# A change to a kernel

A Trainium2 kernel in Tile. Each change is traced through the code before it is run; then its result is given, and at the end why.

## The inputs

The reference program's inputs, by name, type and shape:

~~~text
x: float32 [4, 512, 256]
ctx_1024: float32 [4, 1024, 256]
mask_BxSxS2_bf1: bool [4, 512, 1024]
L0_xattn_w_sim: float32 [768]
L0_xattn_b_sim: float32 [1]
L0_xattn_W_qv: float32 [1024, 256]
L0_xattn_b_qv: float32 [256]
L0_ffn_gate_w: float32 [12, 256]
L0_ffn_expert_bias: float32 [12]
L0_ffn_w1: float32 [8, 512, 256]
L0_ffn_w2: float32 [8, 256, 512]
L1_xattn_Wq: float32 [256, 256]
L1_xattn_Wkv: float32 [256, 512]
L1_xattn_Wo: float32 [256, 256]
L1_ffn_Wg: float32 [256, 8]
L1_ffn_alpha: float32 [8]
L1_ffn_ln_w: float32 [8, 256]
L1_ffn_ln_b: float32 [8, 256]
L1_ffn_fc1_w: float32 [8, 256, 1024]
L1_ffn_fc1_b: float32 [8, 1024]
L1_ffn_fc2_w: float32 [8, 1024, 256]
L1_ffn_fc2_b: float32 [8, 256]
~~~

## The kernel

This version passes the check below.

~~~python
from contextlib import ExitStack
import concourse.bass as bass
import concourse.tile as tile
from concourse import mybir
from concourse.masks import make_identity, make_upper_triangular
from concourse._compat import with_exitstack
F32 = mybir.dt.float32
BF16 = mybir.dt.bfloat16
I32 = mybir.dt.int32
U8 = mybir.dt.uint8
AF = mybir.ActivationFunctionType
ALU = mybir.AluOpType
AX = mybir.AxisListType
PSUM = bass.MemoryType.PSUM
P = 128
NB = 4
S = 512
NT = S // P
M = 1024
NJ = M // P
D = 256
NC = D // P
NH = 4
HD = 64
EX = 8
ET0 = 12
FF0 = 512
FF1 = 1024
EPS = 1e-5
REGION = NB * S
ROW = D + 2
TILES = NB * S * 2 // P + EX - 1
RING = 3
W1ROW = NC * FF1 + 2 * NC + FF1 // P
ATT_SCALE = 0.125
MASKED = 3.0e38
LEAST = -1.0e38
TAKEN = -3.0e38
GROUPS = ((28, 32), (35, 37))
@with_exitstack
def two_layers(ctx: ExitStack, tc: tile.TileContext, io, out):
    nc = tc.nc
    const = ctx.enter_context(tc.tile_pool(name="const", bufs=1))
    res = ctx.enter_context(tc.tile_pool(name="res", bufs=1))
    k8 = ctx.enter_context(tc.tile_pool(name="k8", bufs=6))
    big = ctx.enter_context(tc.tile_pool(name="big", bufs=2))
    k4 = ctx.enter_context(tc.tile_pool(name="k4", bufs=12))
    sm = ctx.enter_context(tc.tile_pool(name="sm", bufs=4))
    ps_s = ctx.enter_context(tc.tile_pool(name="ps_s", bufs=2, space=PSUM))
    ps_t = ctx.enter_context(tc.tile_pool(name="ps_t", bufs=2, space=PSUM))
    ps_m = ctx.enter_context(tc.tile_pool(name="ps_m", bufs=2, space=PSUM))
    dram = ctx.enter_context(tc.tile_pool(name="dram", bufs=1, space=bass.MemoryType.DRAM))
    def t8(shape, name, dt=F32):
        return k8.tile(shape, dt, tag="k8", name=name)
    def t4(shape, name, dt=F32):
        return k4.tile(shape, dt, tag="k4", name=name)
    def tbig(name):
        return big.tile([P, NJ, S], F32, tag="big", name=name)
    def tsmall(shape, tag, dt=F32):
        return sm.tile(shape, dt, tag=tag, name=tag, bufs=2 if tag[:3] in ("rt_", "tp_", "tt_") else None)
    def score_ps(name):
        return ps_s.tile([P, 2, 512], F32, tag="s", name=name)
    def tr_ps(name):
        return ps_t.tile([P, 512], F32, tag="t", name=name)
    def mm_ps(name):
        return ps_m.tile([P, 512], F32, tag="m", name=name)
    ident = const.tile([P, P], F32, tag="ident", name="ident")
    make_identity(nc, ident)
    ones = const.tile([P, P], F32, tag="ones", name="ones")
    nc.gpsimd.memset(ones, 1.0)
    eps = const.tile([P, 1], F32, tag="eps", name="eps")
    nc.gpsimd.memset(eps, EPS)
    desc_i = const.tile([P, ET0], I32, tag="desc_i", name="desc_i")
    nc.gpsimd.iota(desc_i, [[-1, ET0]], base=ET0, channel_multiplier=0)
    desc = const.tile([P, ET0], F32, tag="desc", name="desc")
    nc.gpsimd.tensor_copy(desc, desc_i)
    before = const.tile([P, P], F32, tag="before", name="before")
    make_upper_triangular(nc, before, 1.0, diag=False)
    token_i = const.tile([P, NB * NT + 1], I32, tag="token_i", name="token_i")
    nc.gpsimd.iota(token_i, [[P, NB * NT + 1]], base=0, channel_multiplier=1)
    token = const.tile([P, NB * NT + 1], F32, tag="token", name="token")
    nc.gpsimd.tensor_copy(token, token_i)
    spare = token[:, NB * NT : NB * NT + 1]
    spare_neg = const.tile([P, 1], F32, tag="spare_neg", name="spare_neg")
    nc.gpsimd.tensor_scalar(spare_neg, spare, -1.0, None, ALU.mult)
    base_i = const.tile([P, ET0], I32, tag="base_i", name="base_i")
    nc.gpsimd.iota(base_i, [[REGION, ET0]], base=0, channel_multiplier=0)
    base = const.tile([P, ET0], F32, tag="base", name="base")
    nc.gpsimd.tensor_copy(base, base_i)
    tile_i = const.tile([P, TILES], I32, tag="tile_i", name="tile_i")
    nc.gpsimd.iota(tile_i, [[1, TILES]], base=0, channel_multiplier=0)
    tile_f = const.tile([P, TILES], F32, tag="tile_f", name="tile_f")
    nc.gpsimd.tensor_copy(tile_f, tile_i)
    rows = dram.tile([EX * REGION, ROW], F32, tag="rows", name="rows")
    acc = dram.tile([NB * S + P, D], F32, tag="acc", name="acc")
    ys = dram.tile([2 * NB * S, D], F32, tag="ys", name="ys")
    zeros = t4([P, ROW], "zeros")
    nc.gpsimd.memset(zeros, 0.0)
    nc.gpsimd.dma_start(out=acc[NB * S :, :], in_=zeros[:, 0:D])
    def after(a, b, why):
        info = mybir.DependencyInfo(mybir.DependencyClass.Sync, mybir.DependencyReason.DATA)
        tc.add_manual_dep(a.ins, b.ins.name, info, reason=why)
    def small(name, shape, src):
        t = const.tile(shape, F32, tag=name, name=name)
        nc.scalar.dma_start(out=t, in_=src)
        return t
    x = []
    ctxT = []
    ctxn = {}
    def load_ctxn(b):
        t = t8([P, NJ, D], f"ctxn_{b}")
        nc.sync.dma_start(out=t, in_=io["ctx"][b].rearrange("(j p) d -> p j d", p=P))
        ctxn[b] = t
    for b in range(NB):
        t = res.tile([P, NT, D], F32, tag=f"x{b}", name=f"x_{b}")
        nc.sync.dma_start(out=t, in_=io["x"][b].rearrange("(t p) d -> p t d", p=P))
        x.append(t)
        if b == 0:
            wsim = small("wsim", [P, 3, NC], io["w_sim"])
            bsim = small("bsim", [P, 1], io["b_sim"].partition_broadcast(P))
        t = res.tile([P, NC, M], F32, tag=f"ctxT{b}", name=f"ctxT_{b}")
        last_load = nc.sync.dma_start(out=t, in_=io["ctxT"][b].rearrange("(c p) m -> p c m", p=P))
        ctxT.append(t)
        if b == 0:
            load_ctxn(0)
            wqv = t8([P, 8, D], "wqv")
            nc.sync.dma_start(out=wqv, in_=io["W_qv"].rearrange("(k p) d -> p k d", p=P))
    bqv = small("bqv", [P, D], io["b_qv"].partition_broadcast(P))
    wsim_row = small("wsim_row", [P, D], io["w_sim_row"].partition_broadcast(P))
    gate_w = small("gate_w", [P, NC, ET0], io["gate_wT"].rearrange("(c p) e -> p c e", p=P))
    gate_b = small("gate_b", [ET0, 1], io["expert_bias"])
    wg = small("wg", [P, NC, EX], io["Wg"].rearrange("(c p) e -> p c e", p=P))
    alpha = small("alpha", [P, EX], io["alpha"].partition_broadcast(P))
    fc2b = small("fc2b", [EX, D], io["fc2_b"])
    wq = small("wq", [P, NC, D], io["Wq"].rearrange("(c p) n -> p c n", p=P))
    wkv = small("wkv", [P, NC, 2 * D], io["Wkv"].rearrange("(c p) n -> p c n", p=P))
    wo = small("wo", [P, NC, D], io["Wo"].rearrange("(c p) n -> p c n", p=P))
    fills = []
    for e in range(EX):
        i = nc.gpsimd.dma_start(
            out=rows[e * REGION : (e + 1) * REGION, :].rearrange("(p k) r -> p k r", p=P),
            in_=zeros.unsqueeze(1).to_broadcast([P, REGION // P, ROW]),
        )
        after(i, last_load, "the first loads go before")
        fills.append(i)
    ys_fill = nc.gpsimd.dma_start(
        out=ys[:, :].rearrange("(p k) d -> p k d", p=P),
        in_=zeros[:, 0:D].unsqueeze(1).to_broadcast([P, 2 * NB * S // P, D]),
    )
    after(ys_fill, last_load, "the first loads go before")
    def layernorm(src, name):
        st = tsmall([P, NT, 6], "ln_st")
        mv = tsmall([P, NT, 2], "ln_mv")
        for t in range(NT):
            nc.vector.bn_stats(out=st[:, t, :], in_=src[:, t, :])
            nc.vector.bn_aggr(out=mv[:, t, :], in_=st[:, t, :])
        sd = tsmall([P, NT], "ln_sd")
        nc.scalar.activation(sd, mv[:, :, 1], AF.Sqrt, bias=eps)
        rs = tsmall([P, NT], "ln_rs")
        nc.vector.reciprocal(rs, sd)
        dst = t4([P, NT, D], name)
        for t in range(NT):
            nc.vector.tensor_scalar(
                dst[:, t, :], src[:, t, :], mv[:, t, 0:1], rs[:, t : t + 1], ALU.subtract, ALU.mult
            )
        return dst
    def transposed(src, name):
        for c in range(NC):
            pt = tr_ps(f"{name}_{c}")
            for t in range(NT):
                nc.tensor.transpose(pt[:, bass.ts(t, P)], src[:, t, bass.ts(c, P)], ident)
            yield c, pt
    def to_sbuf(dst, src, name):
        for c, pt in transposed(src, name):
            if c % 2 == 0:
                nc.vector.tensor_copy(dst[:, c, :], pt)
            else:
                nc.scalar.copy(dst[:, c, :], pt)
        return dst
    def softmax_exp(dst, src, scale, negmax):
        tot = tsmall([P, 1], "sx_tot")
        nc.scalar.activation(dst, src, AF.Exp, bias=negmax, scale=scale, accum_out=tot)
        rt = tsmall([P, 1], "sx_rt")
        nc.vector.reciprocal(rt, tot)
        nc.vector.tensor_scalar(dst, dst, rt, None, ALU.mult)
    def turn_probs(dst, p, t, name):
        for g in range(2):
            pt = tr_ps(f"{name}_{g}")
            for j in range(4):
                nc.tensor.transpose(pt[:, bass.ts(j, P)], p[:, bass.ts(4 * g + j, P)], ident)
            d = dst[:, 4 * g : 4 * g + 4, bass.ts(t, P)]
            s = pt.rearrange("p (j n) -> p j n", n=P)
            if g == 0:
                nc.vector.tensor_copy(d, s)
            else:
                nc.scalar.copy(d, s)
    def sim_prep(b):
        xn = layernorm(x[b], f"xn0_{b}")
        eT = t4([P, NC, S], f"eT_{b}")
        qT = t4([P, NC, S], f"q0T_{b}")
        for c, pt in transposed(xn, f"eTp_{b}"):
            nc.vector.tensor_copy(eT[:, c, :], pt)
            nc.vector.tensor_scalar(
                qT[:, c, :], eT[:, c, :], wsim[:, 2, c : c + 1], wsim[:, 1, c : c + 1], ALU.mult, ALU.add
            )
        negmax = tsmall([P, NT], "s0_negmax")
        r = tsmall([P, NT], "s0_r")
        for t in range(NT):
            junk = t4([P, D], f"junk_{b}_{t}")
            nc.vector.tensor_tensor_reduce(
                junk, xn[:, t, :], wsim_row, 1.0, 0.0, ALU.mult, ALU.add, r[:, t : t + 1]
            )
        nc.gpsimd.tensor_tensor(x[b], x[b], bqv.unsqueeze(1).to_broadcast([P, NT, D]), ALU.add)
        return dict(b=b, xn=xn, eT=eT, qT=qT, negmax=negmax, r=r)
    def sim_scores(st, t):
        b = st["b"]
        sp = score_ps(f"s0_{b}_{t}")
        for c in range(NC):
            for h in range(2):
                nc.tensor.matmul(
                    sp[:, h, :], st["qT"][:, c, bass.ts(t, P)], ctxT[b][:, c, bass.ts(h, 512)],
                    start=(c == 0), stop=(c == NC - 1),
                )
        spf = sp.rearrange("p h n -> p (h n)")
        nm = st["negmax"][:, t : t + 1]
        nc.vector.tensor_reduce(nm, spf, AX.X, ALU.max, negate=True)
        p = t4([P, M], f"p0_{b}_{t}")
        softmax_exp(p, spf, 1.0, nm)
        return p
    def sim_finish(st):
        b, xn, eT, aT = st["b"], st["xn"], st["eT"], st["aT"]
        mx = tsmall([P, NT], "b0_mx")
        nc.vector.scalar_tensor_tensor(mx, st["r"], bsim, st["negmax"], ALU.add, ALU.subtract)
        m1 = tsmall([P, 1], "b0_m1")
        nc.vector.tensor_reduce(m1, mx, AX.X, ALU.max)
        gp = tr_ps(f"g0_{b}")
        nc.tensor.transpose(gp[0:1, 0:P], m1, ident)
        g = tsmall([1, 1], "b0_g")
        nc.vector.tensor_reduce(g, gp[0:1, 0:P], AX.X, ALU.max, negate=True)
        hq = t4([P, NC, S], f"hqT_{b}")
        eh = t4([P, NC, S], f"ehT_{b}")
        def attend(c):
            op = mm_ps(f"hq_{b}_{c}")
            for j in range(NJ):
                nc.tensor.matmul(
                    op, ctxn[b][:, j, bass.ts(c, P)], aT[:, j, :], start=(j == 0), stop=(j == NJ - 1)
                )
            nc.scalar.copy(hq[:, c, :], op)
            nc.vector.tensor_tensor(eh[:, c, :], op, eT[:, c, :], ALU.mult)
        attend(0)
        yield
        bp = tr_ps(f"gb0_{b}")
        nc.tensor.matmul(bp[:, 0:1], ones[0:1, :], g, start=True, stop=True)
        gb = tsmall([P, 1], "b0_gb")
        nc.vector.tensor_copy(gb, bp[:, 0:1])
        eb = tsmall([P, NT], "b0_eb")
        es = tsmall([P, 1], "b0_es")
        nc.scalar.activation(eb, mx, AF.Exp, bias=gb, accum_out=es)
        attend(1)
        yield
        hp = tr_ps(f"hc0_{b}")
        nc.tensor.matmul(hp[0:1, D : D + 1], es, ones[:, 0:1], start=True, stop=True)
        for t in range(NT):
            nc.tensor.matmul(
                hp[0:1, 0:D], eb[:, t : t + 1], xn[:, t, :], start=(t == 0), stop=(t == NT - 1)
            )
        rt = tsmall([1, 1], "b0_rt")
        nc.vector.reciprocal(rt, hp[0:1, D : D + 1])
        hr = sm.tile([1, D], F32, tag="b0_hr", name=f"b0_hr_{b}", bufs=1)
        nc.vector.tensor_scalar(hr, hp[0:1, 0:D], rt, None, ALU.mult)
        ops = {}
        def products(t, k, last):
            if not last:
                ops[t] = mm_ps(f"hcq_{b}_{t}")[:, 0:D]
            op = ops[t]
            for c in range(NC):
                for i, (l, w) in enumerate(k):
                    nc.tensor.matmul(
                        op, l[:, c, bass.ts(t, P)], w(c), start=(not last and c == 0 and i == 0),
                        stop=(last and c == NC - 1),
                    )
        late = [(hq, lambda c: wqv[:, 2 + c, :]), (eh, lambda c: wqv[:, 4 + c, :])]
        for t in range(2):
            products(t, late, False)
        yield
        hp = tr_ps(f"hcc0_{b}")
        for c in range(NC):
            nc.tensor.matmul(hp[:, c : c + 1], hr[:, bass.ts(c, P)], ones[0:1, 0:1], start=True, stop=True)
        hc = tsmall([P, NC], "b0_hc")
        nc.vector.tensor_copy(hc, hp[:, 0:NC])
        weff = sm.tile([P, NC, D], F32, tag="weff", name=f"weff_{b}", bufs=1)
        for c in range(NC):
            nc.vector.scalar_tensor_tensor(
                weff[:, c, :], wqv[:, 6 + c, :], hc[:, c : c + 1], wqv[:, c, :], ALU.mult, ALU.add
            )
        for t in range(NT):
            if t >= 2:
                products(t, late, False)
            products(t, [(eT, lambda c: weff[:, c, :])], True)
            nc.vector.tensor_tensor(x[b][:, t, :], ops[t], x[b][:, t, :], ALU.add)
        yield
    def layer0_attention():
        st, ps, routes = {0: sim_prep(0)}, {}, []
        def scores(b, t):
            ps[t] = sim_scores(st[b], t)
        def turns(b, t):
            if t == 0:
                st[b]["aT"] = tbig(f"a0T_{b}")
            turn_probs(st[b]["aT"], ps.pop(t), t, f"a0t_{b}_{t}")
        load_ctxn(1)
        scores(0, 0)
        scores(0, 1)
        turns(0, 0)
        scores(0, 2)
        turns(0, 1)
        scores(0, 3)
        st[1] = sim_prep(1)
        turns(0, 2)
        turns(0, 3)
        for b in range(NB):
            more = b + 1 < NB
            fin = sim_finish(st[b])
            next(fin)
            if more:
                scores(b + 1, 0)
            if routes:
                next(routes[-1])
            next(fin)
            if more:
                scores(b + 1, 1)
            next(fin)
            if more:
                turns(b + 1, 0)
            next(fin)
            r = route_steps(L0, b)
            routes.append(r)
            next(r)
            if more:
                scores(b + 1, 2)
                turns(b + 1, 1)
                scores(b + 1, 3)
                if b + 2 < NB:
                    load_ctxn(b + 2)
                    st[b + 2] = sim_prep(b + 2)
                turns(b + 1, 2)
                next(r)
                next(r)
                turns(b + 1, 3)
                next(r)
        return r
    def ctx_room(k, shape, name):
        return res.tile(shape, F32, tag=f"ctxT{k}", name=name)
    def mha_kv(b):
        kT = ctx_room(0, [P, NC, M], "kT_2") if b == 2 else t8([P, NC, M], f"kT_{b}")
        for n in range(NC):
            for h in range(2):
                op = mm_ps(f"k_{b}_{n}_{h}")
                for c in range(NC):
                    nc.tensor.matmul(
                        op, wkv[:, c, bass.ts(n, P)], ctxT[b][:, c, bass.ts(h, 512)],
                        start=(c == 0), stop=(c == NC - 1),
                    )
                if h == 0:
                    nc.scalar.copy(kT[:, n, bass.ts(h, 512)], op)
                else:
                    nc.vector.tensor_copy(kT[:, n, bass.ts(h, 512)], op)
        v = ctx_room(1, [P, NJ, D], "v_2") if b == 2 else t8([P, NJ, D], f"v_{b}")
        for g in range(NJ // 2):
            op = mm_ps(f"v_{b}_{g}")
            for k in range(2):
                for c in range(NC):
                    nc.tensor.matmul(
                        op[:, bass.ts(k, D)], ctxT[b][:, c, bass.ts(2 * g + k, P)], wkv[:, c, D : 2 * D],
                        start=(c == 0), stop=(c == NC - 1),
                    )
            d = v[:, 2 * g : 2 * g + 2, :].rearrange("p j n -> p (j n)")
            if g % 2 == 0:
                nc.vector.tensor_copy(d, op)
            else:
                nc.scalar.copy(d, op)
        return dict(b=b, kT=kT, v=v)
    def mha_q(st):
        b = st["b"]
        mask = t4([P, NT, M], f"mask_{b}", U8)
        nc.gpsimd.dma_start(out=mask, in_=io["mask"][b].rearrange("(t p) m -> p t m", p=P))
        xn = layernorm(x[b], f"xn2_{b}")
        yield
        xT = to_sbuf(t4([P, NC, S], f"xn2T_{b}"), xn, f"xn2Tp_{b}")
        yield
        qT = t4([P, NC, S], f"q2T_{b}")
        for n in range(NC):
            op = mm_ps(f"q_{b}_{n}")
            for c in range(NC):
                nc.tensor.matmul(
                    op, wq[:, c, bass.ts(n, P)], xT[:, c, :], start=(c == 0), stop=(c == NC - 1)
                )
            if n == 0:
                nc.vector.tensor_copy(qT[:, n, :], op)
            else:
                nc.scalar.copy(qT[:, n, :], op)
        st.update(qT=qT, mask=mask)
        yield
    def mha_scores(st, n, t):
        b = st["b"]
        if n == 0:
            if t == 0:
                st["mbias"] = t8([P, NT, M], f"mbias_{b}", BF16)
            nc.vector.tensor_scalar(
                st["mbias"][:, t, :], st["mask"][:, t, :], 1.0, MASKED, ALU.subtract, ALU.mult
            )
        sps = [score_ps(f"s2_{b}_{n}_{t}_{r}") for r in range(2)]
        for k in range(2):
            for r in range(2):
                at = slice(r * HD, r * HD + HD)
                nc.tensor.matmul(
                    sps[r][:, k, :], st["qT"][at, n, bass.ts(t, P)], st["kT"][at, n, bass.ts(k, 512)],
                    start=True, stop=True,
                )
        ps = []
        tot = sm.tile([P, 2], F32, tag="s2_tot", name=f"s2_tot_{b}_{n}_{t}", bufs=6)
        for r in range(2):
            p = t4([P, M], f"p2_{b}_{n}_{t}_{r}")
            nm = tsmall([P, 1], "s2_nm")
            nc.vector.tensor_tensor_reduce(
                p, sps[r].rearrange("p h n -> p (h n)"), st["mbias"][:, t, :],
                -ATT_SCALE, -ATT_SCALE * LEAST, ALU.add, ALU.min, nm,
            )
            nc.scalar.activation(p, p, AF.Exp, bias=nm, scale=-1.0, accum_out=tot[:, r : r + 1])
            ps.append(p)
        nc.vector.reciprocal(tot, tot)
        return ps, tot
    def mha_turn(aT, p, name, ev):
        for g in range(2):
            pt = tr_ps(f"{name}_{g}")
            for j in range(4):
                nc.tensor.transpose(pt[:, bass.ts(j, P)], p[:, bass.ts(4 * g + j, P)], ident)
            d = aT[:, 512 * g : 512 * g + 512]
            if ev + g == 0:
                nc.vector.tensor_copy(d, pt)
            else:
                nc.scalar.copy(d, pt)
    def mha_turns(st, n, t, ps):
        b = st["b"]
        aT = tbig(f"a2T_{b}_{n}_{t}").rearrange("p (r k) s -> p r (k s)", r=2)
        for r, p in enumerate(ps):
            yield aT
            mha_turn(aT[:, r, :], p, f"a2t_{b}_{n}_{t}_{r}", r)
        yield
    def mha_values(st, n, t, aT, tot):
        b = st["b"]
        op2 = mm_ps(f"o_{b}_{n}_{t}")
        op = op2[:, 0:P]
        rs = sm.tile([P, 2, HD], F32, tag="s2_rs", name=f"s2_rs_{b}_{n}_{t}", bufs=3)
        nc.gpsimd.tensor_copy(rs, tot.unsqueeze(2).to_broadcast([P, 2, HD]))
        for j in range(NJ):
            for r in range(2):
                nc.tensor.matmul(
                    op[r * HD : r * HD + HD, :], st["v"][:, j, bass.ts(2 * n + r, HD)], aT[:, r, bass.ts(j, P)],
                    start=(j == 0), stop=(j == NJ - 1),
                )
        if n == 0:
            st["oT"] = sm.tile([P, NC, P], F32, tag="oT", name=f"oT_{b}_{t}", bufs=1)
        nc.tensor.transpose(op2[:, P : 2 * P], rs.rearrange("p r h -> p (r h)"), ident)
        rT = sm.tile([P, P], F32, tag="s2_rT", name=f"s2_rT_{b}_{n}_{t}", bufs=2)
        nc.scalar.copy(rT, op2[:, P : 2 * P])
        nc.vector.tensor_tensor(st["oT"][:, n, :], op, rT, ALU.mult)
    def mha_out(st, t):
        b = st["b"]
        op = mm_ps(f"wo_{b}_{t}")[:, 0:D]
        for c in range(NC):
            nc.tensor.matmul(op, st["oT"][:, c, :], wo[:, c, :], start=(c == 0), stop=(c == NC - 1))
        nc.vector.tensor_tensor(x[b][:, t, :], op, x[b][:, t, :], ALU.add)
    def layer1_attention(sts):
        units = []
        for _ in mha_q(sts[0]):
            pass
        for b in range(NB):
            units += [(b, t, n) for t in range(NT) for n in range(NC)]
        ps, aTs = {}, {}
        route, queries = None, None
        for i in range(len(units) + 4):
            if i < len(units):
                b, t, n = units[i]
                ps[i] = mha_scores(sts[b], n, t)
            if 0 <= i - 2 < len(units):
                b, t, n = units[i - 2]
                turns = mha_turns(sts[b], n, t, ps[i - 2][0])
                aTs[i - 2] = next(turns)
                next(turns)
            if 0 <= i - 4 < len(units):
                b, t, n = units[i - 4]
                if n == NC - 1:
                    mha_out(sts[b], t)
            if 0 <= i - 3 < len(units):
                b, t, n = units[i - 3]
                mha_values(sts[b], n, t, aTs.pop(i - 3), ps.pop(i - 3)[1])
            if route:
                next(route, None)
            if queries:
                next(queries, None)
            if 0 <= i - 2 < len(units):
                next(turns)
            b = i // (2 * NT) + 1
            if b < NB and i % (2 * NT) == 2:
                queries = mha_q(sts[b] if b in sts else sts.setdefault(b, mha_kv(b)))
                next(queries)
            b, k = divmod(i - 11, 2 * NT)
            if k == 0 and 0 <= b < NB:
                route = route_steps(L1, b)
                next(route)
        for _ in route:
            pass
    def top2(lg, ne, pick):
        shape = [P, NT, ne]
        by_e = desc[:, ET0 - ne :].unsqueeze(1).to_broadcast(shape)
        def over(v):
            return v.unsqueeze(2).to_broadcast(shape)
        m = []
        l = lg
        for k in range(2):
            mk = tsmall([P, NT], f"tp_m{k}")
            nc.vector.tensor_reduce(mk, l, AX.X, ALU.max)
            o = pick[:, k]
            nc.vector.tensor_tensor(o, l, over(mk), ALU.is_equal)
            nc.vector.tensor_tensor(o, o, by_e, ALU.mult)
            at = tsmall([P, NT], f"tp_at{k}")
            nc.vector.tensor_reduce(at, o, AX.X, ALU.max)
            nc.vector.tensor_tensor(o, o, over(at), ALU.is_equal)
            m.append(mk)
            if k == 0:
                l = tsmall(shape, "tp_l")
                nc.vector.scalar_tensor_tensor(l, o, TAKEN, lg, ALU.mult, ALU.add)
        d = tsmall([P, NT], "tp_d")
        nc.vector.tensor_tensor(d, m[1], m[0], ALU.subtract)
        e = tsmall([P, NT], "tp_e")
        nc.scalar.activation(e, d, AF.Exp)
        den = tsmall([P, NT], "tp_den")
        nc.vector.tensor_scalar(den, e, 1.0, None, ALU.add)
        w = tsmall([P, 2, NT], "tp_w")
        nc.vector.reciprocal(w[:, 0], den)
        nc.vector.tensor_tensor(w[:, 1], e, w[:, 0], ALU.mult)
        return w
    class Layer:
        def __init__(self, n, ne, nf, w, bias):
            self.n, self.ne, self.nf, self.w, self.bias = n, ne, nf, w, bias
            self.run = []
            self.state = {}
    L0 = Layer(0, ET0, FF0 // P, gate_w, gate_b)
    L1 = Layer(1, EX, FF1 // P, wg, None)
    scatters, row_loads, y_stores = [], [], []
    def route_norm(L, b):
        st = tsmall([P, NT, 6], "ln_st")
        mv = tsmall([P, NT, 2], "ln_mv")
        for t in range(NT):
            nc.vector.bn_stats(out=st[:, t, :], in_=x[b][:, t, :])
            nc.vector.bn_aggr(out=mv[:, t, :], in_=st[:, t, :])
        sd = tsmall([P, NT], "ln_sd")
        nc.scalar.activation(sd, mv[:, :, 1], AF.Sqrt, bias=eps)
        rs = tsmall([P, NT], "ln_rs")
        nc.vector.reciprocal(rs, sd)
        buf = t8([P, 2, NT, ROW], f"rowbuf{L.n}_{b}")
        if L.n == 0:
            xn = buf[:, 0, :, 0:D]
        else:
            xn = t4([P, NT, D], f"xn3_{b}")
            v2 = tsmall([P, NT], "rt_v2")
            nc.vector.tensor_tensor(v2, mv[:, :, 1], rs, ALU.mult)
            nc.vector.tensor_tensor(v2, v2, rs, ALU.mult)
            sd2 = tsmall([P, NT], "rt_sd2")
            nc.scalar.activation(sd2, v2, AF.Sqrt, bias=eps)
            rz = tsmall([P, NT], "rt_rz")
            nc.vector.reciprocal(rz, sd2)
        for t in range(NT):
            nc.vector.tensor_scalar(
                xn[:, t, :], x[b][:, t, :], mv[:, t, 0:1], rs[:, t : t + 1], ALU.subtract, ALU.mult
            )
        for k in range(2):
            for t in range(NT):
                if L.n == 1:
                    nc.gpsimd.tensor_scalar(buf[:, k, t, 0:D], xn[:, t, :], rz[:, t : t + 1], None, ALU.mult)
                elif k == 1:
                    nc.gpsimd.tensor_copy(buf[:, 1, t, 0:D], xn[:, t, :])
            at = token[:, b * NT : (b + 1) * NT]
            if L.n == 0 and k == 1:
                nc.gpsimd.tensor_scalar(buf[:, k, :, D], at, float(NB * S), None, ALU.add)
            else:
                nc.gpsimd.tensor_copy(buf[:, k, :, D], at)
        L.state[b] = dict(xn=xn, buf=buf)
    def route_steps(L, b):
        ne = L.ne
        route_norm(L, b)
        yield
        if L.n == 1:
            yield
        xT = to_sbuf(t4([P, NC, S], f"xn{L.n}rT_{b}"), L.state[b]["xn"], f"xn{L.n}rTp_{b}")
        yield
        lt_ps = mm_ps(f"lgT{L.n}_{b}")[0:ne, :]
        for c in range(NC):
            nc.tensor.matmul(lt_ps, L.w[:, c, :], xT[:, c, :], start=(c == 0), stop=(c == NC - 1))
        lt = t4([ET0, S], f"lgTs{L.n}_{b}")[0:ne, :]
        if L.bias is not None:
            nc.vector.tensor_scalar(lt, lt_ps, L.bias, None, ALU.add)
        else:
            nc.vector.tensor_copy(lt, lt_ps)
        yield
        lgp = mm_ps(f"lg{L.n}_{b}")[:, 0 : NT * ne].rearrange("p (t e) -> p t e", e=ne)
        for t in range(NT):
            nc.tensor.transpose(lgp[:, t, :], lt[:, bass.ts(t, P)], ident[0:ne, 0:ne])
        lg = tsmall([P, NT, ne], "rt_lg")
        nc.vector.tensor_copy(lg, lgp)
        st = L.state.pop(b)
        buf, xn = st["buf"], st["xn"]
        shape = [P, 2, NT, ne]
        pick = tsmall(shape, "rt_pick")
        w = top2(lg, ne, pick)
        cnt = tsmall([P, NT, ne], "rt_cnt")
        nc.vector.tensor_tensor(cnt, pick[:, 0], pick[:, 1], ALU.add)
        yield
        if L.n == 1:
            yield
        pp = mm_ps(f"pos{L.n}_{b}")
        at_ps = pp[:, 0 : NT * ne].rearrange("p (t e) -> p t e", e=ne)
        tot = pp[:, NT * ne : 2 * NT * ne].rearrange("p (t e) -> p t e", e=ne)
        nc.tensor.matmul(at_ps, before, cnt, start=True, stop=True)
        nc.tensor.matmul(tot, ones, cnt, start=True, stop=True)
        r = const.tile([P, NT + 1, ne], F32, tag=f"run{L.n}{b}", name=f"run{L.n}_{b}")
        nc.vector.tensor_copy(r[:, 0, :], L.run[b - 1] if b else base[:, 0:ne])
        for t in range(NT):
            nc.vector.tensor_tensor(r[:, t + 1, :], tot[:, t, :], r[:, t, :], ALU.add)
        L.run.append(r[:, NT, :])
        at = tsmall([P, NT, ne], "rt_atp")
        nc.vector.tensor_tensor(at, at_ps, r[:, 0:NT, :], ALU.add)
        tmp = tsmall(shape, "rt_tmp")
        nc.vector.tensor_tensor(tmp, pick, at.unsqueeze(1).to_broadcast(shape), ALU.mult)
        pos = tsmall([P, 2, NT], "rt_pos")
        nc.vector.tensor_reduce(pos, tmp, AX.X, ALU.add)
        pos_i = tsmall([P, 2, NT], "rt_posi", I32)
        nc.vector.tensor_copy(pos_i, pos)
        wk = tsmall([P, 2, NT], "rt_wk")
        if L.n == 0:
            nc.vector.tensor_copy(buf[:, :, :, D + 1], w)
            nc.vector.tensor_reduce(wk, pick[:, :, :, EX:], AX.X, ALU.add)
            nc.vector.tensor_tensor(wk, wk, w, ALU.mult)
            wz = tsmall([P, NT], "rt_wz")
            nc.vector.tensor_tensor(wz, wk[:, 0], wk[:, 1], ALU.add)
        else:
            al = alpha.unsqueeze(1).unsqueeze(1).to_broadcast(shape)
            tmp2 = tsmall(shape, "rt_tmp2")
            nc.vector.tensor_tensor(tmp2, pick, al, ALU.mult)
            nc.vector.tensor_reduce(wk, tmp2, AX.X, ALU.add)
            nc.vector.tensor_tensor(wk, wk, w, ALU.mult)
            nc.vector.tensor_copy(buf[:, :, :, D + 1], wk)
        for k in range(2):
            for t in range(NT):
                i = nc.gpsimd.indirect_dma_start(
                    out=rows[:, :],
                    out_offset=bass.IndirectOffsetOnAxis(ap=pos_i[:, k, t : t + 1], axis=0),
                    in_=buf[:, k, t, :], in_offset=None,
                    bounds_check=EX * REGION - 1, oob_is_err=False,
                )
                if scatters:
                    tc.declare_no_dep(i.ins, group="rows", reason="no two tokens have the same row")
                for f in fills + row_loads:
                    after(i, f, "the rows are filled, and those of the other layer read, before")
                tc.add_to_no_dep_group("rows", i.ins)
                scatters.append(i)
        if L.n == 0:
            for t in range(NT):
                xs = x[b][:, t, :]
                nc.vector.scalar_tensor_tensor(xs, xn[:, t, :], wz[:, t : t + 1], xs, ALU.mult, ALU.add)
            yield
            return
        nc.vector.tensor_tensor(pick, pick, wk.unsqueeze(3).to_broadcast(shape), ALU.mult)
        comb = tsmall([P, NT, EX], "rt_comb")
        nc.vector.tensor_tensor(comb, pick[:, 0], pick[:, 1], ALU.add)
        yield
        cp = tr_ps(f"cT_{b}")
        for k in range(NT):
            nc.tensor.transpose(cp[0:EX, bass.ts(k, P)], comb[:, k, :], ident)
        cT = t4([EX, S], f"combT_{b}")
        nc.scalar.copy(cT, cp[0:EX, :])
        yield
        for k in range(0, NT, 2):
            op = mm_ps(f"b2_{b}_{k}")
            for j in range(2):
                nc.tensor.matmul(
                    op[:, bass.ts(j, D)], cT[:, bass.ts(k + j, P)], fc2b, start=True, stop=True
                )
            xs = x[b][:, k : k + 2, :]
            nc.vector.tensor_tensor(xs, op.rearrange("p (j d) -> p j d", d=D), xs, ALU.add)
        nc.sync.dma_start(out=acc[b * S : (b + 1) * S, :].rearrange("(t p) d -> p t d", p=P), in_=x[b])
        yield
    def tile_table(L):
        lim = L.run[NB - 1][:, 0:EX]
        big_shape = [P, TILES, EX]
        n = tsmall([P, EX], "tt_n")
        nc.vector.tensor_tensor(n, lim, base[:, 0:EX], ALU.subtract)
        nc.vector.tensor_scalar(n, n, float(P - 1), None, ALU.add)
        n_i = tsmall([P, EX], "tt_ni", I32)
        nc.vector.tensor_copy(n_i, n)
        nc.vector.tensor_scalar(n_i, n_i, 7, None, ALU.logical_shift_right)
        nt = tsmall([P, EX], "tt_nt")
        nc.vector.tensor_copy(nt, n_i)
        c = tsmall([P, EX], "tt_c")
        nc.vector.tensor_copy(c[:, 0:1], nt[:, 0:1])
        for e in range(1, EX):
            nc.vector.tensor_tensor(c[:, e : e + 1], c[:, e - 1 : e], nt[:, e : e + 1], ALU.add)
        past = t4(big_shape, f"tt_past{L.n}")
        nc.vector.tensor_tensor(
            past, c.unsqueeze(1).to_broadcast(big_shape), tile_f.unsqueeze(2).to_broadcast(big_shape), ALU.is_le
        )
        ef = const.tile([P, TILES], F32, tag="tt_ef", name=f"tt_ef{L.n}")
        nc.vector.tensor_reduce(ef, past, AX.X, ALU.add)
        nc.vector.tensor_scalar(ef, ef, float(EX - 1), None, ALU.min)
        step = tsmall([P, EX], "tt_step")
        nc.vector.tensor_scalar(step, nt, float(-P), float(REGION), ALU.mult, ALU.add)
        tmp = t4(big_shape, f"tt_tmp{L.n}")
        nc.vector.tensor_tensor(tmp, past, step.unsqueeze(1).to_broadcast(big_shape), ALU.mult)
        off = const.tile([P, TILES], F32, tag="tt_off", name=f"tt_off{L.n}")
        nc.vector.tensor_reduce(off, tmp, AX.X, ALU.add)
        nc.vector.scalar_tensor_tensor(off, tile_f, float(P), off, ALU.mult, ALU.add)
        tab = const.tile([P, 3, TILES], I32, tag="tab", name=f"tab{L.n}")
        nc.vector.tensor_copy(tab[:, 0, :], ef)
        nc.vector.tensor_scalar(tab[:, 1, :], off, float(EX * REGION - P), None, ALU.min)
        nc.vector.tensor_scalar(tab[:, 2, 0:RING], ef[:, 0:RING], 0.0, None, ALU.not_equal)
        nc.vector.tensor_tensor(tab[:, 2, RING:], ef[:, RING:], ef[:, 0 : TILES - RING], ALU.not_equal)
        dl = tsmall([P, EX], "tt_dl")
        nc.vector.tensor_tensor(dl[:, 0 : EX - 1], lim[:, 1:], lim[:, 0 : EX - 1], ALU.subtract)
        nc.vector.tensor_scalar(dl[:, EX - 1 :], lim[:, EX - 1 :], -1.0, None, ALU.mult)
        nc.vector.tensor_tensor(tmp, past, dl.unsqueeze(1).to_broadcast(big_shape), ALU.mult)
        left = const.tile([P, TILES], F32, tag="tt_left", name=f"tt_left{L.n}")
        nc.vector.tensor_reduce(left, tmp, AX.X, ALU.add)
        nc.vector.tensor_tensor(left, left, off, ALU.subtract)
        nc.vector.tensor_scalar(left, left, lim[:, 0:1], None, ALU.add)
        valid = const.tile([P, TILES], F32, tag="tt_valid", name=f"tt_valid{L.n}")
        nc.vector.tensor_scalar(valid, left, token[:, 0:1], None, ALU.is_gt)
        aside = const.tile([P, TILES], F32, tag="tt_aside", name=f"tt_aside{L.n}")
        if L.n == 0:
            past_ys = float(2 * NB * S)
            nc.vector.tensor_scalar(aside, valid, -past_ys, past_ys, ALU.mult, ALU.add)
        else:
            nc.vector.tensor_scalar(aside, valid, spare_neg, spare, ALU.mult, ALU.add)
        total = const.tile([1, 1], I32, tag="tt_total", name=f"tt_total{L.n}")
        nc.vector.tensor_copy(total, c[0:1, EX - 1 :])
        return tab, valid, aside, total
    def ring_slots(L):
        slots = []
        if L.n == 0:
            for s in range(RING):
                if s % 2 == 0:
                    t = tbig(f"w0s_{s}").rearrange("p (h w) n -> p h (w n)", w=2)
                h = 2 * (s % 2)
                slots.append((t[:, h, :], t[:, h + 1, :]))
        else:
            for s in range(RING):
                w1 = res.tile([P, W1ROW], F32, tag=f"ctxT{s}", name=f"w1s_{s}")
                w2 = t8([P, FF1 // P * D], f"w2s_{s}")
                slots.append((w1, w2))
        for s in range(RING):
            for part in range(2):
                ring_load(L, slots[s], part, slice(0, 1))
        return slots
    def ring_load(L, slot, part, e, **kw):
        src = io[f"w{part + 1}p{L.n}"][e].rearrange("a p f -> p (a f)")
        nc.sync.dma_start(out=slot[part], in_=src, **kw)
    def moe(L, slots):
        nf, n = L.nf, L.n
        ff = nf * P
        tab, valid, aside, total = tile_table(L)
        rts, tos, hTs, aTs, regs = {}, {}, {}, {}, {}
        def reg(k, i, hi):
            return nc.values_load(
                tab[0:1, k, i : i + 1], engines=[mybir.EngineType.SP], min_val=0, max_val=hi,
                skip_runtime_bounds_check_because="the table is clamped to this range where it is made",
            )
        def load_rows(i):
            rt = t4([P, ROW], f"row{n}_{i}")
            ld = nc.sync.dma_start(out=rt, in_=rows[bass.ds(reg(1, i, EX * REGION - P), P), :])
            for sc in scatters:
                after(ld, sc, "a tile's rows come from any of them")
            row_loads.append(ld)
            rts[i] = rt
        def load_w(i, part):
            if part == 0:
                regs[i] = (reg(0, i, EX - 1), reg(2, i, 1))
            e, chg = regs[i]
            ring_load(L, slots[i % RING], part, bass.ds(e, 1), cond=chg, bounds_check="skip_entire_dma")
        def turn(i):
            w1 = slots[i % RING][0]
            to = sm.tile([P, 1], I32, tag="to", name=f"to{n}_{i}", bufs=6)
            nc.vector.scalar_tensor_tensor(
                to, rts[i][:, D : D + 1], valid[:, i : i + 1], aside[:, i : i + 1], ALU.mult, ALU.add
            )
            tos[i] = to
            pt = tr_ps(f"ht{n}_{i}")
            hT = t4([P, NC, P], f"hT{n}_{i}")
            for c in range(NC):
                nc.tensor.transpose(pt[:, bass.ts(c, P)], rts[i][:, bass.ts(c, P)], ident)
            if n == 0:
                nc.vector.tensor_copy(hT.rearrange("p c n -> p (c n)"), pt[:, 0:D])
            else:
                for c in range(NC):
                    at = NC * ff + c
                    nc.vector.tensor_scalar(
                        hT[:, c, :], pt[:, bass.ts(c, P)], w1[:, at : at + 1], w1[:, at + NC : at + NC + 1],
                        ALU.mult, ALU.add,
                    )
            hTs[i] = hT
        def up(i):
            w1 = slots[i % RING][0]
            hT = hTs.pop(i)
            hp = score_ps(f"hp{n}_{i}")
            aT = t4([P, nf, P], f"aT{n}_{i}") if n == 0 else tbig(f"aT{n}_{i}")[:, :, 0:P]
            for f in range(nf):
                o = hp[:, f // 4, bass.ts(f % 4, P)]
                for c in range(NC):
                    nc.tensor.matmul(
                        o, w1[:, c * ff + f * P : c * ff + f * P + P], hT[:, c, :],
                        start=(c == 0), stop=(c == NC - 1),
                    )
            if n == 0:
                nc.scalar.activation(aT.rearrange("p f n -> p (f n)"), hp[:, 0, :], AF.Silu)
            else:
                for f in range(nf):
                    at = NC * ff + 2 * NC + f
                    nc.scalar.activation(
                        aT[:, f, :], hp[:, f // 4, bass.ts(f % 4, P)], AF.Gelu_apprx_tanh, bias=w1[:, at : at + 1]
                    )
            aTs[i] = aT
        def down(i):
            w2 = slots[i % RING][1]
            aT = aTs.pop(i)
            rt = rts.pop(i)
            to = tos.pop(i)
            op = mm_ps(f"y{n}_{i}")[:, 0:D]
            for f in range(nf):
                nc.tensor.matmul(
                    op, aT[:, f, :], w2[:, f * D : f * D + D], start=(f == 0), stop=(f == nf - 1)
                )
            y = t4([P, D], f"yw{n}_{i}")
            nc.vector.tensor_scalar(y, op, rt[:, D + 1 : D + 2], None, ALU.mult)
            where = bass.IndirectOffsetOnAxis(ap=to[:, 0:1], axis=0)
            if n == 0:
                st = nc.gpsimd.indirect_dma_start(
                    out=ys[:, :], out_offset=where, in_=y, in_offset=None,
                    bounds_check=2 * NB * S - 1, oob_is_err=False,
                )
                if y_stores:
                    tc.declare_no_dep(st.ins, group="ys", reason="no two tiles have the same row")
                    after(st, ys_fill, "the rows are filled before")
                tc.add_to_no_dep_group("ys", st.ins)
                y_stores.append(st)
            else:
                nc.gpsimd.indirect_dma_start(
                    out=acc[:, :], out_offset=where, in_=y, in_offset=None,
                    bounds_check=NB * S + P - 1, oob_is_err=True, compute_op=ALU.add,
                )
        def run(lo, hi, at=None):
            for i in range(lo, min(lo + 2, hi)):
                load_rows(i)
            for i in range(lo, min(lo + RING, hi)):
                for part in range(2):
                    load_w(i, part)
            turn(lo)
            for i in range(lo, hi + 1):
                if i < hi:
                    if i + 2 < hi:
                        load_rows(i + 2)
                    up(i)
                    if i + RING < hi:
                        load_w(i + RING, 0)
                    if i + 1 < hi:
                        turn(i + 1)
                if i > lo:
                    down(i - 1)
                    if i - 1 + RING < hi:
                        load_w(i - 1 + RING, 1)
                if i == at:
                    used.append(
                        nc.values_load(
                            total[0:1, 0:1], engines=None, min_val=0, max_val=TILES,
                            skip_runtime_bounds_check_because="at most TILES: one tile of each expert is not full",
                        )
                    )
        def rest(k):
            if k == len(GROUPS[n]):
                return
            lo = GROUPS[n][k]
            with tc.If(used[0] > lo):
                run(lo, GROUPS[n][k + 1] if k + 1 < len(GROUPS[n]) else TILES)
                rest(k + 1)
        used = []
        run(0, GROUPS[n][0], 8)
        rest(0)
    def layer0_experts(route):
        slots = ring_slots(L0)
        sts = {0: mha_kv(0)}
        for _ in route:
            pass
        sts[1] = mha_kv(1)
        moe(L0, slots)
        sts[2] = mha_kv(2)
        for b in range(NB):
            y = t8([P, 2, NT, D], f"yb_{b}")
            for k in range(2):
                at = (k * NB + b) * S
                ld = nc.sync.dma_start(out=y[:, k], in_=ys[at : at + S, :].rearrange("(t p) d -> p t d", p=P))
                for i in y_stores:
                    after(ld, i, "a token's rows come from any of them")
            for k in range(2):
                nc.vector.tensor_tensor(x[b], y[:, k], x[b], ALU.add)
        return sts
    def layer1_experts():
        moe(L1, ring_slots(L1))
        nc.sync.dma_start(
            out=out.rearrange("b s d -> (b s) d").rearrange("(q r) d -> q (r d)", q=16),
            in_=acc[0 : NB * S, :].rearrange("(q r) d -> q (r d)", q=16),
        )
    with tc.manual_schedule(engines={mybir.EngineType.PE}):
        route = layer0_attention()
        with tc.manual_schedule(engines={mybir.EngineType.SP}):
            sts = layer0_experts(route)
        layer1_attention(sts)
        with tc.manual_schedule(engines={mybir.EngineType.SP}):
            layer1_experts()
def _layouts(i):
    import numpy as np
    def a(name):
        return np.asarray(i[name])
    def cols(v):
        v = v.reshape(*v.shape[:-1], v.shape[-1] // P, P)
        return np.moveaxis(v, -1, 0)
    def chunks(v):
        e, r, n = v.shape
        return v.reshape(e, r // P, P, n).transpose(0, 2, 1, 3).reshape(e, P, r // P * n)
    ctx = a("ctx_1024")
    return {
        "x": a("x"),
        "ctx": ctx,
        "ctxT": ctx.transpose(0, 2, 1),
        "mask": a("mask_BxSxS2_bf1").view(np.uint8),
        "w_sim": cols(a("L0_xattn_w_sim").reshape(3, D)),
        "b_sim": a("L0_xattn_b_sim"),
        "W_qv": a("L0_xattn_W_qv"),
        "b_qv": a("L0_xattn_b_qv"),
        "w_sim_row": a("L0_xattn_w_sim")[0:D],
        "gate_wT": a("L0_ffn_gate_w").T,
        "expert_bias": a("L0_ffn_expert_bias").reshape(ET0, 1),
        "w1p0": chunks(a("L0_ffn_w1").transpose(0, 2, 1)),
        "w2p0": chunks(a("L0_ffn_w2").transpose(0, 2, 1)),
        "Wq": a("L1_xattn_Wq"),
        "Wkv": a("L1_xattn_Wkv"),
        "Wo": a("L1_xattn_Wo"),
        "Wg": a("L1_ffn_Wg"),
        "alpha": a("L1_ffn_alpha"),
        "w1p1": np.concatenate(
            [
                chunks(a("L1_ffn_fc1_w")),
                chunks(a("L1_ffn_ln_w")[:, :, None]),
                chunks(a("L1_ffn_ln_b")[:, :, None]),
                chunks(a("L1_ffn_fc1_b")[:, :, None]),
            ],
            axis=2,
        ),
        "w2p1": chunks(a("L1_ffn_fc2_w")),
        "fc2_b": a("L1_ffn_fc2_b"),
    }
def kernel(**inputs):
    import numpy as np
    import concourse.bacc as bacc
    from concourse.bass_utils import run_bass_kernel_spmd
    nc = bacc.Bacc("TRN2", target_bir_lowering=False, num_devices=1)
    arrays, io = {}, {}
    for name, v in _layouts(inputs).items():
        v = np.ascontiguousarray(v)
        arrays[f"in_{name}"] = v
        io[name] = nc.dram_tensor(f"in_{name}", v.shape, mybir.dt.from_np(v.dtype), kind="ExternalInput").ap()
    out = nc.dram_tensor("out", (NB, S, D), F32, kind="ExternalOutput").ap()
    with tile.TileContext(nc) as tc:
        two_layers(tc, io, out)
    r = run_bass_kernel_spmd(nc, [arrays], core_ids=[0])
    return r.results[0]["out"]
~~~

## The check

Each version is built for the chip and then run in the instruction-level simulator with its race detector on. The run must end, and the outputs must be finite and agree with the reference within bounds. A version can fail by a data race, a semaphore race, a deadlock, NaN or inf, wrong values, a read of memory that it has not written, or a refusal by the build. The simulator fills memory that was never written with NaN and refuses most reads of bytes that still belong to an earlier tile. Tile gives a tile its slot at its first write; tiles of one tag take their slots in the order in which the code first writes them, while other ready work may be reordered; a deadlock over slots is found when the kernel is built.

## Change 1, to the kernel above

~~~diff
--- before.py
+++ after.py
@@ -194,8 +194,10 @@
                 nc.vector.tensor_copy(d, s)
             else:
                 nc.scalar.copy(d, s)
-    def sim_prep(b):
-        xn = layernorm(x[b], f"xn0_{b}")
+    def sim_norm(b):
+        return dict(b=b, xn=layernorm(x[b], f"xn0_{b}"))
+    def sim_prep(st):
+        b, xn = st["b"], st["xn"]
         eT = t4([P, NC, S], f"eT_{b}")
         qT = t4([P, NC, S], f"q0T_{b}")
         for c, pt in transposed(xn, f"eTp_{b}"):
@@ -203,15 +205,17 @@
             nc.vector.tensor_scalar(
                 qT[:, c, :], eT[:, c, :], wsim[:, 2, c : c + 1], wsim[:, 1, c : c + 1], ALU.mult, ALU.add
             )
-        negmax = tsmall([P, NT], "s0_negmax")
+        nc.gpsimd.tensor_tensor(x[b], x[b], bqv.unsqueeze(1).to_broadcast([P, NT, D]), ALU.add)
+        st.update(eT=eT, qT=qT, negmax=tsmall([P, NT], "s0_negmax"))
+    def sim_rows(st):
+        b, xn = st["b"], st["xn"]
         r = tsmall([P, NT], "s0_r")
         for t in range(NT):
             junk = t4([P, D], f"junk_{b}_{t}")
             nc.vector.tensor_tensor_reduce(
                 junk, xn[:, t, :], wsim_row, 1.0, 0.0, ALU.mult, ALU.add, r[:, t : t + 1]
             )
-        nc.gpsimd.tensor_tensor(x[b], x[b], bqv.unsqueeze(1).to_broadcast([P, NT, D]), ALU.add)
-        return dict(b=b, xn=xn, eT=eT, qT=qT, negmax=negmax, r=r)
+        st["r"] = r
     def sim_scores(st, t):
         b = st["b"]
         sp = score_ps(f"s0_{b}_{t}")
@@ -300,54 +304,63 @@
             nc.vector.tensor_tensor(x[b][:, t, :], ops[t], x[b][:, t, :], ALU.add)
         yield
     def layer0_attention():
-        st, ps, routes = {0: sim_prep(0)}, {}, []
+        st, ps = {0: sim_norm(0)}, {}
         def scores(b, t):
             ps[t] = sim_scores(st[b], t)
         def turns(b, t):
             if t == 0:
                 st[b]["aT"] = tbig(f"a0T_{b}")
             turn_probs(st[b]["aT"], ps.pop(t), t, f"a0t_{b}_{t}")
+        def step():
+            if route is not None:
+                next(route)
+        sim_prep(st[0])
+        st[1] = sim_norm(1)
         load_ctxn(1)
         scores(0, 0)
         scores(0, 1)
+        sim_rows(st[0])
         turns(0, 0)
         scores(0, 2)
         turns(0, 1)
         scores(0, 3)
-        st[1] = sim_prep(1)
+        sim_prep(st[1])
         turns(0, 2)
         turns(0, 3)
+        route = None
         for b in range(NB):
             more = b + 1 < NB
             fin = sim_finish(st[b])
             next(fin)
+            if b + 2 < NB:
+                st[b + 2] = sim_norm(b + 2)
+            step()
             if more:
                 scores(b + 1, 0)
-            if routes:
-                next(routes[-1])
             next(fin)
+            step()
             if more:
                 scores(b + 1, 1)
             next(fin)
+            step()
             if more:
                 turns(b + 1, 0)
             next(fin)
-            r = route_steps(L0, b)
-            routes.append(r)
-            next(r)
             if more:
+                sim_rows(st[b + 1])
                 scores(b + 1, 2)
                 turns(b + 1, 1)
                 scores(b + 1, 3)
                 if b + 2 < NB:
                     load_ctxn(b + 2)
-                    st[b + 2] = sim_prep(b + 2)
+                    sim_prep(st[b + 2])
+            step()
+            if more:
                 turns(b + 1, 2)
-                next(r)
-                next(r)
                 turns(b + 1, 3)
-                next(r)
-        return r
+            route = route_steps(L0, b)
+            next(route)
+        return route
     def ctx_room(k, shape, name):
         return res.tile(shape, F32, tag=f"ctxT{k}", name=name)
     def mha_kv(b):
~~~

### Trace

1. The hunks in order.
 - `sim_prep(b)` splits. `sim_norm(b)` makes `xn0_b` (tag k4, plus `ln_*` smalls). `sim_prep(st)` makes `eT`, `q0T` and the `tr_ps` turns.
 - The `x[b] + bqv` add on GpSimd moves ahead of the row sums, and `negmax` is named in `st.update`.
 - `sim_rows(st)` now makes `s0_r` and the `junk` tiles, and stores `st["r"]`.
 - `layer0_attention` gains `step()`, which advances `route`. The norm of b+2 is made after the first `next(fin)`.
 - The route of batch b gets one `next` at the end of trip b and four `step()` calls in trip b+1. These sit after `next(fin)` number 1, 2 and 3, and after the preparation of b+2. Tags touched include m, t, s, k4, k8 and big.

2. Names and keys.
 - `sim_rows(st[0])` runs before the loop, and `sim_rows(st[b + 1])` runs in trip b after the fourth `next(fin)`. `sim_finish(st[b + 1])` reads `st["r"]` only in trip b+1. For b=3 the rows are made in trip 2.
 - `st[2]` and `st[3]` are made by `sim_norm` in trips 0 and 1, before `sim_prep(st[b + 2])` of the same trip.
 - `route = None` is assigned before the first `step()`. Every key is present in time.

3. Does the bqv add reach `x[b]` too early or too late? `sim_norm` reads `x[b]` in `bn_stats` and `tensor_scalar`, and is traced before the add. The row sums read `xn` and `wsim_row`, not `x[b]`. The residual add in `sim_finish` comes later. Tile tracks these accesses, so the values stay the same.

4. Is the route advanced the right number of times? For layer 0, `route_steps` yields after the norm, after `xT`, after `lt`, after `cnt`, and after the scatters and the x update. Trip 0 takes the norm and trip 1 takes the other four. Route 1's `L.run[0]` therefore exists before its last section in trip 2. Route 3 is returned with only the norm done, and `for _ in route: pass` in `layer0_experts` finishes it. The count is right.

5. Slots of k4, twelve of them, in trip 1.
 - After `next(fin)` 1 and the norm of batch 3, the live tiles are `xn0_1`, `eT_1`, `hqT_1`, `ehT_1`, `xn0_2`, `eT_2`, `q0T_2` and `xn0_3`, which is 8.
 - The first `step()` adds `xn0rT_0` (9) and `scores(2, 0)` adds one (10). The second `step()` adds `lgTs` (11), after which `xn0rT_0` is free because its matmuls precede. `scores(2, 1)` then makes 11, or 12 if the release is late.
 - `zeros` is a further holder until the fills complete, and those depend only on the loads. The pool holds out, with little to spare.

6. Slots of k8, six of them, in trip 1. `wqv`, `ctxn_1`, `ctxn_2` and `rowbuf0_0` make 4. `ctxn_1` is free after `attend(1)`. `ctxn_3` then comes, and `rowbuf0_1` after `rowbuf0_0` has been scattered. At most five or six are live, so this closes.

7. PSUM tag m. `ps_m` has `bufs=2`, and each `[P, 512]` F32 tile is 2048 bytes, one bank by the Trainium skill's page on PSUM. The pools take 2×2 + 2 + 2 = 8 banks, so there is no spare one. `sim_finish` uses the tag as follows.
 - `next(fin)` 1: `hq_b_0`, read by the ScalarE copy and the VectorE product, then free.
 - `next(fin)` 2: `hq_b_1`, likewise.
 - `next(fin)` 3: `for t in range(2): products(t, late, False)` creates `ops[0]` and `ops[1]` with `ops[t] = mm_ps(...)[:, 0:D]`, opens both groups with `start`, and yields with both still open.
 - `next(fin)` 4: `products(t, [(eT, lambda c: weff[:, c, :])], True)` adds the last products. Only then does `nc.vector.tensor_tensor(x[b][:, t, :], ops[t], ...)` read them and allow release.

 Between 3 and 4, both m slots are held.

8. What runs between 3 and 4? The old code ran only `turns(b + 1, 0)`, which uses `tr_ps`, tag t. The old single advance of `routes[-1]` stood between 1 and 2, where no m tile stays open. The new code has:

 `next(fin)` / `step()` / `if more: turns(b + 1, 0)` / `next(fin)`

 Which section of the route is that `step()`?

9. The trips by hand.
 - Trip 0: `route` is None, so all `step()` calls are empty. At its end route 0 does its norm.
 - Trip 1, after `next(fin)` 1: the section with `to_sbuf(...)` and `tr_ps`, no m tile.
 - Trip 1, after `next(fin)` 2: `lt_ps = mm_ps("lgT0_0")`, one m tile, released by the bias add on VectorE. `next(fin)` 3 can then get its two slots.
 - Trip 1, after `next(fin)` 3: the section begins with `lgp = mm_ps(f"lg{L.n}_{b}")`, and four `nc.tensor.transpose(lgp[:, t, :], ...)` write it.

 This is a third m tile while `hcq_1_0` and `hcq_1_1` hold the two slots.

10. Could the scheduler move around it? `layer0_attention` runs inside `tc.manual_schedule(engines={mybir.EngineType.PE})`, so TensorE work keeps the written order, and tiles of a tag are first written in code order. The first transpose into `lgp` needs a slot of tag m. That slot is freed after VectorE reads `hcq_1_0`. VectorE needs the closing matmul with `weff`, which stands on TensorE after the `lgp` transposes. The wait is a cycle.
 - Could one of the two `hcq` tiles be free? Neither has a reader before `next(fin)` 4, and both are written again there, so their lifetimes span the point.
 - Could `weff` be ready early? Its values do not matter, because the matmul itself stands behind the blocked transpose.

11. The remaining place is the fourth `step()`, with `pos0_b` in tag m. It follows `next(fin)` 4, whose m tiles are all closed by then, so it is harmless. The third `step()` in trips 2 and 3 would repeat the same cycle.

12. Weighing. Names, values, k4 and k8 close. The third `step()` of trip 1 asks for a third tile of a two-slot PSUM tag while both holders can be freed only by later TensorE instructions. Neither data nor timing alters this, and the slot search at build should meet it before anything runs. The forecast is a deadlock over slots of tag m.

Verdict before the run: it deadlocks (chance of passing: 3 in 100).

### Result

The version deadlocked.

~~~text
DeadlockException: Deadlock detected!
Tile lg0_0_738 (needed by I-739, InstMatmult from kernel.py::621) is waiting for a slot of tag 'm' of pool 'ps_m' (bufs=2); all of that tag's slots are held by hcq_1_0_728, hcq_1_1_733.
If the tiles on a line above must be live at the same time, raise bufs= for their tag or give some of them another tag.
  line 992, in kernel: with tile.TileContext(nc) as tc:
~~~

## Trying a fix

Steps 9 and 10 found it: in trip 1 the third `step()` makes `lg0_0`, while `hcq_1_0` and `hcq_1_1` hold both slots of tag m. The repair must put the transposes into `lg0_0` behind the closing `weff` matmuls; all four advances can stay.

~~~diff
--- before.py
+++ after.py
@@ -343,8 +343,8 @@
                 scores(b + 1, 1)
             next(fin)
-            step()
             if more:
                 turns(b + 1, 0)
             next(fin)
+            step()
             if more:
                 sim_rows(st[b + 1])
~~~

After the fourth `next(fin)` every `hcq` group is closed on TensorE ahead of `lgp`, so VectorE can read it and free a slot. The same move serves trips 2 and 3. `lgTs0_0` lives longer, but no k4 tile is first written between its old and new last use; about 11 of 12 are live there. The later `step()` still finds `cnt` made. The main risk is a second deadlock so far hidden by this one. Chance of passing: 88 in 100.

The patched version passed the check.

The run confirms that the moved `step()` removes the cycle in every trip and that no second deadlock was behind it; the patched version was not run on a chip. The patch cures the fault for the check. It gives up the route section between the third and fourth `next(fin)`, and in trip 3 the last two advances now stand together. Putting that `step()` ahead of the third `next(fin)` is another place, untested. So the word "must" before the run was too strong: the transposes into `lg0_0` may also stand ahead of the products that open the `hcq` groups, and only the stretch between opening and closing is barred.

## Why change 1 failed

A tile whose reader waits for a later TensorE instruction keeps its slot across every tile that written order puts in between. The deadlock comes from `bufs=2` of `ps_m` and from `tc.manual_schedule(engines={mybir.EngineType.PE})`.

Before the change, the section with `lgp` ran at the end of its own batch's trip, behind the fourth `next(fin)`, and for the last batch in `layer0_experts`, when no `hcq` group was open.

On a chip. The build stops while the instructions are being ordered, so no program exists and nothing reaches a chip.

The trace in hindsight. The forecast was right, by the right cause; steps 7 to 10 decided it. The result bears out the section count of steps 4 and 9, and trip 1 as the first failure. The repeats that step 11 expects in trips 2 and 3 were not reached in the failing version. The patched version settles the open margins of k4 and k8 for its own order: it keeps those buffers and builds. It also keeps the fourth `step()`, which step 11 called harmless.

To carry over. When a change puts a generator's next section between two yields of another generator, count per tag the tiles already left open across the yields, and add the most that the new section holds at once. A tile that the section both makes and releases counts too, as `lgp` does here. Compare the sum with `bufs` wherever the releasing instruction has to come behind the new one, as a manual schedule can require.
